# Per-batch LoRA conditioning, then a top-1 expert LoRA feed-forward with residual

A Trainium2 kernel in raw Bass, and a series of changes to it. Each change is traced through the code, then its result is given.

The kernel handles eight batches of 256 tokens and 1024 features, holding the features on 128 partitions in eight blocks. Setup multiplies the selected `A` factors by `W_up` and by the expert and gate rows, giving `p_map` and `u_map`. Then for each batch the tensor engine forms the rank-16 projection in `part_ps`, the expert projections and gate differences in `uzd_ps`, and pairwise votes in `count_ps`. The vector engine keeps the winning expert's rows in `v`, the tensor engine forms the output in `y_ps`, and the vector engine adds it into `x_sb`, which is stored. Each engine runs its own program, and named semaphores order every handover, with `b % 2` buffers for `u_part`, `uz`, `wins` and `v`.

## The reference

~~~python
import numpy as np
import jax
import jax.numpy as jnp
def _softmax(x, axis=-1):
    return jax.nn.softmax(x, axis=axis)
def _gelu(x):
    return jax.nn.gelu(x, approximate=True)
def _silu(x):
    return jax.nn.silu(x)
def _sigmoid(x):
    return jax.nn.sigmoid(x)
def _layernorm(x, axis=-1, eps=1e-05):
    m = jnp.mean(x, axis=axis, keepdims=True)
    v = jnp.var(x, axis=axis, keepdims=True)
    return (x - m) / jnp.sqrt(v + eps)
def _scatter_add(tgt, idx, src, axis=0):
    return tgt.at[idx].add(src)
def _segment_sum(src, seg, n):
    return jax.ops.segment_sum(src, seg, n)
kernel_name = 'mk_adaln_ffn_d1_seqx_r4_6d2b28'
def setup_inputs(seed: int=0):
    np.random.seed(seed)
    _w = jnp.asarray
    def _rec_inputs():
        import jax
        import jax.numpy as jnp
        _rk = jax.random.key(seed)
        x = -0.000125 + 0.9999 * jax.random.normal(jax.random.fold_in(_rk, 1), (8, 256, 1024), jnp.float32)
        _lenS = 256 - jax.random.randint(jax.random.fold_in(_rk, 7), (8,), 0, max(1, 256 // 4) + 1, jnp.int32)
        _lenS2 = 256 - jax.random.randint(jax.random.fold_in(_rk, 8), (8,), 0, max(1, 256 // 4) + 1, jnp.int32)
        itok_B_3_7 = jax.random.randint(jax.random.fold_in(_rk, 11), (8,), 3, 8, jnp.int32)
        return (x, itok_B_3_7)
    x, itok_B_3_7 = _rec_inputs()
    def _L0_cond_setup():
        import jax, jax.numpy as jnp
        import numpy as np
        RANK = 16
        ALPHA = 16.0
        SCALING = ALPHA / RANK
        N_ADAPTERS = 8
        IN_F = 1024
        OUT_F = 1024
        BATCH = 4
        SEQ = 512
        key = jax.random.key(seed)
        kx, ka, kb, ki = jax.random.split(key, 4)
        x = jax.random.normal(kx, (BATCH, SEQ, IN_F), dtype=jnp.float32)
        A = jax.random.normal(ka, (N_ADAPTERS, OUT_F, RANK), dtype=jnp.float32) * 0.02
        B = jax.random.normal(kb, (N_ADAPTERS, RANK, IN_F), dtype=jnp.float32) * 0.02
        adapter_ids = jax.random.randint(ki, (BATCH,), 0, N_ADAPTERS, dtype=jnp.int32)
        return {'x': x, 'A': A, 'B': B, 'adapter_ids': adapter_ids}
    _L0_cond_all = _L0_cond_setup()
    _L0_cond_in = {k: v for k, v in _L0_cond_all.items() if k in ('A', 'B')}
    del _L0_cond_all
    def _L0_ffn_setup():
        import jax, jax.numpy as jnp
        import numpy as np
        NUM_EXPERTS = 4
        HIDDEN = 1024
        RANK = 8
        ALPHA = 8.0
        SCALE = ALPHA / RANK
        key = jax.random.key(seed)
        ks = jax.random.split(key, 6)
        B, T, H, E, R = (4, 1024, HIDDEN, NUM_EXPERTS, RANK)
        x = jax.random.normal(ks[0], (B, T, H), dtype=jnp.float32)
        W_up = jax.random.normal(ks[1], (H, H), dtype=jnp.float32) / np.sqrt(H)
        gate_w = jax.random.normal(ks[2], (E, H), dtype=jnp.float32) / np.sqrt(H)
        expert_bias = jnp.zeros((E,), dtype=jnp.float32)
        lora_A = jax.random.normal(ks[3], (E, R, H), dtype=jnp.float32) / np.sqrt(H)
        lora_B = jax.random.normal(ks[4], (E, H, R), dtype=jnp.float32) * 0.01
        return {'x': x, 'W_up': W_up, 'gate_w': gate_w, 'expert_bias': expert_bias, 'lora_A': lora_A, 'lora_B': lora_B}
    _L0_ffn_all = _L0_ffn_setup()
    _L0_ffn_in = {k: v for k, v in _L0_ffn_all.items() if k in ('W_up', 'gate_w', 'expert_bias', 'lora_A', 'lora_B')}
    del _L0_ffn_all
    return {'x': x, 'itok_B_3_7': itok_B_3_7, 'L0_cond_A': _L0_cond_in['A'], 'L0_cond_B': _L0_cond_in['B'], 'L0_ffn_W_up': _L0_ffn_in['W_up'], 'L0_ffn_gate_w': _L0_ffn_in['gate_w'], 'L0_ffn_expert_bias': _L0_ffn_in['expert_bias'], 'L0_ffn_lora_A': _L0_ffn_in['lora_A'], 'L0_ffn_lora_B': _L0_ffn_in['lora_B']}
def reference(x, itok_B_3_7, L0_cond_A, L0_cond_B, L0_ffn_W_up, L0_ffn_gate_w, L0_ffn_expert_bias, L0_ffn_lora_A, L0_ffn_lora_B):
    import jax
    import jax.numpy as jnp
    def _L0_cond_ref(x, A, B, adapter_ids):
        import jax, jax.numpy as jnp
        import numpy as np
        RANK = 16
        ALPHA = 16.0
        SCALING = ALPHA / RANK
        N_ADAPTERS = 8
        IN_F = 1024
        OUT_F = 1024
        BATCH = 4
        SEQ = 512
        B_sel = B[adapter_ids]
        A_sel = A[adapter_ids]
        Bx = jnp.einsum('bni,bri->bnr', x, B_sel)
        out = jnp.einsum('bnr,bor->bno', Bx, A_sel)
        return out * SCALING
    def _L0_ffn_ref(x, W_up, gate_w, expert_bias, lora_A, lora_B):
        import jax, jax.numpy as jnp
        import numpy as np
        NUM_EXPERTS = 4
        HIDDEN = 1024
        RANK = 8
        ALPHA = 8.0
        SCALE = ALPHA / RANK
        B, T, H = x.shape
        E = gate_w.shape[0]
        x_flat = x.reshape(-1, H)
        logits = x_flat @ gate_w.T + expert_bias
        top1 = jnp.argmax(logits, axis=-1)
        one_hot = jax.nn.one_hot(top1, E, dtype=x_flat.dtype)
        base_out = jnp.einsum('bth,oh->bto', x, W_up)
        z = jnp.einsum('nh,erh->ner', x_flat, lora_A)
        d = jnp.einsum('ner,ehr->neh', z, lora_B) * SCALE
        delta = jnp.einsum('neh,ne->nh', d, one_hot)
        return base_out + delta.reshape(B, T, H)
    x = x + _L0_ffn_ref(_L0_cond_ref(x, L0_cond_A, L0_cond_B, itok_B_3_7), L0_ffn_W_up, L0_ffn_gate_w, L0_ffn_expert_bias, L0_ffn_lora_A, L0_ffn_lora_B)
    return x
_drawn_inputs = setup_inputs
def setup_inputs(seed=0):
    import zlib
    import numpy as np
    out = dict(_drawn_inputs(seed))
    spreads = {'L0_ffn_expert_bias': (0.0, 0.8)}
    factors = {'L0_ffn_gate_w': 8.0, 'L0_ffn_lora_A': 8.0, 'L0_ffn_lora_B': 8.0}
    for name, (base, spread) in spreads.items():
        noise = np.random.default_rng([zlib.crc32(name.encode()), seed]).standard_normal(out[name].shape)
        drawn = base * np.exp(spread * noise) if base else spread * noise
        out[name] = jnp.asarray(drawn.astype(out[name].dtype))
    for name, factor in factors.items():
        out[name] = (out[name] * factor).astype(out[name].dtype)
    return out
~~~

## The kernel

This version passes the check below.

~~~python
from contextlib import ExitStack
import concourse.bass as bass
from concourse import mybir
F32 = mybir.dt.float32
BF16 = mybir.dt.bfloat16
ALU = mybir.AluOpType
P = 128
Q = 32
BANK = 512
def adaln_ffn(nc, x, ids, cond_a, cond_b, w_up, lora_a_gate, lora_b, bias_pairs, pair_votes,
              votes_needed, out):
    NB, _, KB, T = x.shape
    NA, _, _, R = cond_a.shape
    H = w_up.shape[3]
    ER = lora_b.shape[0]
    E = lora_a_gate.shape[2] - ER
    NPAIR = E * (E - 1) // 2
    G = ER + NPAIR
    NP2 = NB // 2
    WCH = w_up.shape[0]
    WK = KB // WCH
    HALF = H // 2
    assert 2 * R == Q and ER == Q and 4 * Q == P and KB == 8 and NB * R == P and HALF == BANK
    assert 2 * T == BANK
    with ExitStack() as ctx:
        def sb(name, shape, dt=F32):
            return ctx.enter_context(nc.sbuf_tensor(name, shape, dt))
        def sem(name):
            return ctx.enter_context(nc.semaphore(name))
        x_sb = sb("x_sb", [P, NB, KB * T])
        w_sb = sb("w_sb", [P, WCH, WK, H])
        a_raw = sb("a_raw", [P, NB, KB, R])
        a_sel = sb("a_sel", [P, KB, NB, R])
        b_sel = sb("b_sel", [P, NB, KB, R])
        b_pad = sb("b_pad", [P, NB, KB, Q])
        lg_sb = sb("lg_sb", [P, KB, ER + E])
        spread = sb("spread", [P, NP2, P // Q, Q])
        g_sb = sb("g_sb", [P, ER + E])
        g_rows = sb("g_rows", [P, G])
        u_map = sb("u_map", [P, NP2, Q + G])
        p_map = sb("p_map", [P, NP2, BANK])
        bias_sb = sb("bias_sb", [P, 2])
        margin = sb("margin", [P, 1])
        votes32 = sb("votes32", [P, P])
        votes = sb("votes", [P, P], BF16)
        needed = sb("needed", [P, 1])
        u_part = sb("u_part", [P, 2, T])
        uz = sb("uz", [P, 2, T])
        wins = sb("wins", [P, 2, T], BF16)
        v = sb("v", [P, 2, T])
        y_ps = ctx.enter_context(nc.psum_tensor("y_ps", [P, 2, 2, BANK], F32))
        part_ps = ctx.enter_context(nc.psum_tensor("part_ps", [P, BANK], F32))
        uzd_ps = ctx.enter_context(nc.psum_tensor("uzd_ps", [P, BANK], F32))
        count_ps = ctx.enter_context(nc.psum_tensor("count_ps", [P, BANK], F32))
        setup_ps = ctx.enter_context(nc.psum_tensor("setup_ps", [P, BANK], F32))
        x_loaded = [sem(f"x_loaded{b}") for b in range(NB)]
        w_loaded = [sem(f"w_loaded{c}") for c in range(WCH)]
        a_loaded = sem("a_loaded")
        b_loaded = sem("b_loaded")
        lg_loaded = sem("lg_loaded")
        lora_b_loaded = sem("lora_b_loaded")
        small_loaded = sem("small_loaded")
        stored = sem("stored")
        cleared = sem("cleared")
        eye_ready = sem("eye_ready")
        a_ready = sem("a_ready")
        b_padded = sem("b_padded")
        margin_ready = sem("margin_ready")
        votes_ready = sem("votes_ready")
        g_done = sem("g_done")
        g_copied = sem("g_copied")
        g_rows_ready = sem("g_rows_ready")
        u_map_done = sem("u_map_done")
        u_map_ready = sem("u_map_ready")
        lora_spread = sem("lora_spread")
        p_done = sem("p_done")
        p_low_ready = sem("p_low_ready")
        p_high_ready = sem("p_high_ready")
        parts_done = sem("parts_done")
        parts_copied = sem("parts_copied")
        uzd_done = sem("uzd_done")
        uz_copied = sem("uz_copied")
        wins_ready = sem("wins_ready")
        count_done = sem("count_done")
        v_ready = sem("v_ready")
        y_done = sem("y_done")
        y_added = sem("y_added")
        block = ctx.enter_context(nc.Block())
        @block.sync
        def _(sp):
            for c in range(WCH):
                sp.dma_start(w_sb[:, c], w_up[c]).then_inc(w_loaded[c], 16)
            for b in range(NB):
                sp.dma_start(x_sb[:, b], x[b]).then_inc(x_loaded[b], 16)
            for b in range(NB):
                sp.wait_ge(y_added, 2 * b + 2)
                sp.dma_start(out[b], x_sb[:, b]).then_inc(stored, 16)
            sp.wait_ge(stored, 16 * NB)
        @block.scalar
        def _(act):
            act.dma_start(lg_sb[:], lora_a_gate).then_inc(lg_loaded, 16)
            adapter = [act.value_load(ids[0:1, b:b + 1], min_val=0, max_val=NA - 1)
                       for b in range(NB)]
            for b in range(NB):
                act.dma_start(a_raw[:, b], cond_a[bass.ds(adapter[b], 1)]
                              .rearrange("a p k r -> (a p) k r")).then_inc(a_loaded, 16)
            for b in range(NB):
                act.dma_start(b_sel[:, b], cond_b[bass.ds(adapter[b], 1)]
                              .rearrange("a p k r -> (a p) k r")).then_inc(b_loaded, 16)
            act.dma_start(p_map[Q:2 * Q, 0], lora_b[:, 0:HALF]).then_inc(lora_b_loaded, 16)
            act.dma_start(p_map[3 * Q:P, 0], lora_b[:, HALF:H]).then_inc(lora_b_loaded, 16)
            act.dma_start(bias_sb[2 * Q:2 * Q + NPAIR], bias_pairs).then_inc(small_loaded, 16)
            act.dma_start(votes32[2 * Q:2 * Q + NPAIR], pair_votes).then_inc(small_loaded, 16)
            act.dma_start(needed[:], votes_needed).then_inc(small_loaded, 16)
            def copy_parts(b):
                act.wait_ge(parts_done, b + 1)
                if b >= 2:
                    act.wait_ge(uzd_done, b - 1)
                nc.scalar.copy(u_part[:, b % 2], part_ps[:, 0:T]).then_inc(parts_copied, 1)
            def copy_uz(b):
                act.wait_ge(uzd_done, b + 1)
                if b >= 2:
                    act.wait_ge(v_ready, b - 1)
                for half in range(2):
                    nc.scalar.copy(uz[2 * Q * half:2 * Q * (half + 1), b % 2],
                                   uzd_ps[0:2 * Q, 0:T]).then_inc(uz_copied, 1)
            act.wait_ge(lora_b_loaded, 32)
            for row in (Q, 3 * Q):
                nc.scalar.copy(p_map[row:row + Q, 1:NP2], p_map[row:row + Q, 0].unsqueeze(1)
                               .to_broadcast([Q, NP2 - 1, HALF])).then_inc(lora_spread, 1)
            act.wait_ge(p_done, 1)
            for j in range(NP2):
                nc.scalar.copy(p_map[0:Q, j], y_ps[Q * j:Q * (j + 1), 0, 0]).then_inc(p_low_ready, 1)
                if j == 0:
                    copy_parts(0)
                    copy_uz(0)
            for b in range(1, NB):
                copy_parts(b)
                copy_uz(b)
        @block.gpsimd
        def _(pool):
            nc.gpsimd.memset(b_pad[:], 0.0).then_inc(cleared, 1)
            nc.gpsimd.memset(spread[:], 0.0).then_inc(cleared, 1)
            nc.gpsimd.memset(u_map[:, :, 0:Q], 0.0).then_inc(cleared, 1)
            pool.wait_ge(cleared, 2)
            nc.gpsimd.affine_select(out=spread[:], in_=spread[:], compare_op=ALU.not_equal, fill=1.0,
                                    base=0, pattern=[[-Q, NP2], [0, P // Q], [-1, Q]],
                                    channel_multiplier=1).then_inc(eye_ready, 1)
            pool.wait_ge(cleared, 3)
            for c in range(P // Q):
                if c:
                    pool.wait_ge(eye_ready, 1 + c)
                nc.gpsimd.affine_select(out=u_map[:, :, 0:Q], in_=u_map[:, :, 0:Q],
                                        compare_op=ALU.not_equal, fill=1.0, base=-Q * c,
                                        pattern=[[0, NP2], [-1, Q]],
                                        channel_multiplier=1).then_inc(eye_ready, 1)
        @block.vector
        def _(dve):
            dve.wait_ge(a_loaded, 16 * NB)
            for half in range(2):
                ks = slice(KB // 2 * half, KB // 2 * (half + 1))
                nc.vector.tensor_copy(a_sel[:, ks].rearrange("p k b r -> p b k r"),
                                      a_raw[:, :, ks]).then_inc(a_ready, 1)
            dve.wait_ge(cleared, 1)
            dve.wait_ge(b_loaded, 16 * NB)
            for odd in range(2):
                nc.vector.tensor_copy(b_pad[:, odd::2, :, R * odd:R * (odd + 1)],
                                      b_sel[:, odd::2]).then_inc(b_padded, 1)
            rows = slice(2 * Q, 2 * Q + NPAIR)
            dve.wait_ge(small_loaded, 48)
            nc.vector.tensor_tensor(margin[rows], bias_sb[rows, 0:1], bias_sb[rows, 1:2],
                                    ALU.subtract).then_inc(margin_ready, 1)
            nc.vector.tensor_copy(votes[rows], votes32[rows]).then_inc(votes_ready, 1)
            dve.wait_ge(g_done, 1)
            nc.vector.tensor_copy(g_sb[:], setup_ps[:, 0:ER + E]).then_inc(g_copied, 1)
            dve.wait_ge(g_copied, 1)
            nc.vector.tensor_copy(g_rows[:, 0:ER], g_sb[:, 0:ER]).then_inc(g_rows_ready, 1)
            at = ER
            for e in range(E - 1):
                nc.vector.tensor_scalar(g_rows[:, at:at + E - 1 - e], g_sb[:, ER + e + 1:ER + E],
                                        g_sb[:, ER + e:ER + e + 1], None,
                                        ALU.subtract).then_inc(g_rows_ready, 1)
                at += E - 1 - e
            dve.wait_ge(u_map_done, 1)
            nc.vector.tensor_copy(u_map[:, :, Q:Q + G],
                                  setup_ps[:, 0:NP2 * G].rearrange("p (j g) -> p j g", j=NP2)
                                  ).then_inc(u_map_ready, 1)
            def find_wins(b):
                if b == 0:
                    dve.wait_ge(margin_ready, 1)
                dve.wait_ge(uzd_done, b + 1)
                if b >= 2:
                    dve.wait_ge(count_done, b - 1)
                nc.vector.tensor_scalar(wins[rows, b % 2], uzd_ps[rows, 0:T], margin[rows], None,
                                        ALU.is_le).then_inc(wins_ready, 1)
            def choose(b):
                dve.wait_ge(count_done, b + 1)
                dve.wait_ge(uz_copied, 2 * b + 2)
                if b >= 2:
                    dve.wait_ge(y_done, 2 * (b - 1))
                nc.vector.scalar_tensor_tensor(out=v[:, b % 2], in0=count_ps[:, 0:T],
                                               scalar=needed[:], in1=uz[:, b % 2],
                                               op0=ALU.is_ge, op1=ALU.mult).then_inc(v_ready, 1)
            def add_x(b, half):
                dve.wait_ge(y_done, 2 * b + half + 1)
                xs = x_sb[:, b].rearrange("p (h m n) -> p h m n", h=2, m=2)[:, :, half]
                nc.vector.tensor_tensor(xs, y_ps[:, half], xs, ALU.add).then_inc(y_added, 1)
            dve.wait_ge(p_done, 1)
            for j in range(NP2):
                nc.vector.tensor_copy(p_map[2 * Q:3 * Q, j],
                                      y_ps[Q * j:Q * (j + 1), 0, 1]).then_inc(p_high_ready, 1)
                if j == 0:
                    find_wins(0)
                    choose(0)
            for b in range(NB):
                add_x(b, 0)
                if b + 1 < NB:
                    find_wins(b + 1)
                    choose(b + 1)
                add_x(b, 1)
        @block.tensor
        def _(pe):
            pe.wait_ge(lg_loaded, 16)
            for k in range(KB):
                pe.wait_ge(a_ready, 2 * k // KB + 1)
                mm = nc.tensor.matmul(setup_ps[:, 0:ER + E], a_sel[:, k], lg_sb[:, k],
                                      start=(k == 0), stop=(k == KB - 1))
            mm.then_inc(g_done, 1)
            def multiply_w(c):
                pe.wait_ge(w_loaded[c], 16)
                for k in range(WK * c, WK * (c + 1)):
                    for half in range(2):
                        mm = nc.tensor.matmul(y_ps[:, 0, half], a_sel[:, k],
                                              w_sb[:, c, k % WK, HALF * half:HALF * (half + 1)],
                                              start=(k == 0), stop=(k == KB - 1))
                if c == WCH - 1:
                    mm.then_inc(p_done, 1)
            def spread_g():
                pe.wait_ge(g_rows_ready, E)
                pe.wait_ge(eye_ready, 1)
                for j in range(NP2):
                    mm = nc.tensor.matmul(setup_ps[:, G * j:G * (j + 1)],
                                          spread[:, j], g_rows[:], start=True, stop=True)
                mm.then_inc(u_map_done, 1)
            def multiply_b(b):
                if b == 0:
                    pe.wait_ge(b_padded, 2)
                else:
                    pe.wait_ge(parts_copied, b)
                pe.wait_ge(x_loaded[b], 16)
                for k in range(KB):
                    c = k % 4
                    mm = nc.tensor.matmul(part_ps[Q * c:Q * (c + 1), 0:T], b_pad[:, b, k],
                                          x_sb[:, b, T * k:T * (k + 1)],
                                          start=(k < 4), stop=(k >= 4))
                mm.then_inc(parts_done, 1)
            def make_uzd(b):
                pe.wait_ge(parts_copied, b + 1)
                if b == 0:
                    pe.wait_ge(u_map_ready, 1)
                    pe.wait_ge(eye_ready, 1 + P // Q)
                else:
                    pe.wait_ge(uz_copied, 2 * b)
                    pe.wait_ge(wins_ready, b)
                nc.tensor.matmul(uzd_ps[0:Q + G, 0:T], u_map[:, b // 2], u_part[:, b % 2],
                                 start=True, stop=True).then_inc(uzd_done, 1)
            def count_votes(b):
                pe.wait_ge(wins_ready, b + 1)
                if b == 0:
                    pe.wait_ge(votes_ready, 1)
                else:
                    pe.wait_ge(v_ready, b)
                nc.tensor.matmul(count_ps[:, 0:T], votes[2 * Q:2 * Q + NPAIR],
                                 wins[2 * Q:2 * Q + NPAIR, b % 2],
                                 start=True, stop=True).then_inc(count_done, 1)
            def make_y(b, half):
                if half == 0:
                    pe.wait_ge(v_ready, b + 1)
                    pe.wait_ge(p_low_ready, b // 2 + 1)
                    pe.wait_ge(p_high_ready, b // 2 + 1)
                    if b == 0:
                        pe.wait_ge(lora_b_loaded, 32)
                        pe.wait_ge(p_low_ready, NP2)
                        pe.wait_ge(p_high_ready, NP2)
                    if b == 2:
                        pe.wait_ge(lora_spread, 2)
                if b:
                    pe.wait_ge(y_added, 2 * (b - 1) + half + 1)
                for m in range(2):
                    for side in range(2):
                        rows = slice(2 * Q * side, 2 * Q * (side + 1))
                        o = P * (2 * half + m)
                        mm = nc.tensor.matmul(y_ps[:, half, side, T * m:T * (m + 1)],
                                              p_map[rows, b // 2, o:o + P], v[rows, b % 2],
                                              start=True, stop=True)
                mm.then_inc(y_done, 1)
            for c in range(WCH):
                multiply_w(c)
                if c == 0:
                    spread_g()
            multiply_b(0)
            make_uzd(0)
            count_votes(0)
            for b in range(NB):
                if b + 1 < NB:
                    multiply_b(b + 1)
                make_y(b, 0)
                if b + 1 < NB:
                    make_uzd(b + 1)
                make_y(b, 1)
                if b + 1 < NB:
                    count_votes(b + 1)
def kernel(x, itok_B_3_7, L0_cond_A, L0_cond_B, L0_ffn_W_up, L0_ffn_gate_w, L0_ffn_expert_bias,
           L0_ffn_lora_A, L0_ffn_lora_B):
    import numpy as np
    import concourse.bacc as bacc
    from concourse.bass_utils import run_bass_kernel_spmd
    x, ids = np.asarray(x), np.asarray(itok_B_3_7)
    A, B, W = np.asarray(L0_cond_A), np.asarray(L0_cond_B), np.asarray(L0_ffn_W_up)
    gate, bias = np.asarray(L0_ffn_gate_w), np.asarray(L0_ffn_expert_bias)
    lora_a, lora_b = np.asarray(L0_ffn_lora_A), np.asarray(L0_ffn_lora_B)
    NB, T, H = x.shape
    NA, _, R = A.shape
    E, RL, _ = lora_a.shape
    KB, WCH = H // P, 4
    first = [e for e in range(E) for f in range(e + 1, E)]
    second = [f for e in range(E) for f in range(e + 1, E)]
    votes = np.zeros((len(first), P), np.float32)
    needed = np.zeros((P, 1), np.float32)
    for side in (Q, 3 * Q):
        for e in range(E):
            cols = slice(side + RL * e, side + RL * (e + 1))
            needed[cols] = E - 1 - e
            for n, (a, b) in enumerate(zip(first, second)):
                votes[n, cols] = (a == e) * 1.0 - (b == e) * 1.0
    arrays = {
        "x": x.reshape(NB, T, KB, P).transpose(0, 3, 2, 1),
        "ids": ids.reshape(1, NB),
        "cond_a": A.reshape(NA, KB, P, R).transpose(0, 2, 1, 3),
        "cond_b": B.reshape(NA, R, KB, P).transpose(0, 3, 2, 1),
        "w_up": W.reshape(H, WCH, KB // WCH, P).transpose(1, 3, 2, 0),
        "lora_a_gate": np.concatenate([lora_a.reshape(E * RL, H), gate]).reshape(E * RL + E, KB, P)
        .transpose(2, 1, 0),
        "lora_b": lora_b.transpose(0, 2, 1).reshape(E * RL, H),
        "bias_pairs": np.stack([bias[first], bias[second]], axis=1),
        "pair_votes": votes,
        "votes_needed": needed,
    }
    nc = bacc.Bacc("TRN2", target_bir_lowering=False, num_devices=1)
    arrays = {f"in_{name}": np.ascontiguousarray(a) for name, a in arrays.items()}
    ins = [nc.dram_tensor(name, a.shape, mybir.dt.from_np(a.dtype), kind="ExternalInput").ap()
           for name, a in arrays.items()]
    y = nc.dram_tensor("out_y", (NB, P, KB, T), F32, kind="ExternalOutput").ap()
    adaln_ffn(nc, *ins, y)
    r = run_bass_kernel_spmd(nc, [arrays], core_ids=[0])
    return np.ascontiguousarray(r.results[0]["out_y"].transpose(0, 3, 2, 1)).reshape(NB, T, H)
~~~

## The check

Each version is built for the chip and then run in the instruction-level simulator with its race detector on. The run must end, and the outputs must be finite and agree with the reference within bounds. A version can fail by a data race (a PSUM bank conflict among them), a semaphore race, a deadlock, NaN or inf, wrong values, a read of memory that it has not written, or a refusal by the build. The simulator fills memory that was never written with NaN and refuses most reads of bytes that still belong to an earlier tile.

## Change 1, to the kernel above

~~~diff
--- before.py
+++ after.py
@@ -279,7 +279,6 @@
                     pe.wait_ge(p_low_ready, b // 2 + 1)
                     pe.wait_ge(p_high_ready, b // 2 + 1)
                     if b == 0:
-                        pe.wait_ge(lora_b_loaded, 32)
                         pe.wait_ge(p_low_ready, NP2)
                         pe.wait_ge(p_high_ready, NP2)
                     if b == 2:
~~~

The change removes `pe.wait_ge(lora_b_loaded, 32)` from the `b == 0` branch of `make_y`, leaving the waits on `p_low_ready` and `p_high_ready`. Two things are to be checked: whether the remaining waits order both `lora_b` loads into `p_map[:, 0]` before the tensor engine reads them, and whether every `p_low_ready` increment follows the scalar engine's own wait on `lora_b_loaded`.

The scalar queue issues two loads into slice 0, `p_map[Q:2 * Q, 0]` and `p_map[3 * Q:P, 0]`, each adding 16 to `lora_b_loaded`. The Trainium skill's page "DMA: Bandwidth & Descriptors" states that only a DMA's full 16 means its data has landed, so 32 takes both loads complete. `make_y(0, 0)` reads `p_map[rows, b // 2, o:o + P]` on rows 0:64 and 64:128, which include both loaded groups, and it still executes `pe.wait_ge(p_low_ready, NP2)` with `NP2` equal to 4.

The four `p_low_ready` increments come from the `for j in range(NP2)` copies on the scalar engine. Above that loop, on the same queue, stand `act.wait_ge(lora_b_loaded, 32)`, the two broadcast copies and `act.wait_ge(p_done, 1)`. The copy for `j == 0` cannot issue until the first of these waits has passed, so even one `p_low_ready` increment implies 32.

The chain is therefore loads, scalar wait, copies, `p_low_ready`, matmul. Batch 1 reads slice 0 further down the same tensor program, behind that wait.

Verdict: it passes the check.

Result: the version passed the check.

## Change 2, to the kernel above

~~~diff
--- before.py
+++ after.py
@@ -10,7 +10,8 @@
 def adaln_ffn(nc, x, ids, cond_a, cond_b, w_up, lora_a_gate, lora_b, bias_pairs, pair_votes,
               votes_needed, out):
     NB, _, KB, T = x.shape
-    NA, _, _, R = cond_a.shape
+    NA = cond_a.shape[1]
+    R = cond_a.shape[2] // KB
     H = w_up.shape[3]
     ER = lora_b.shape[0]
     E = lora_a_gate.shape[2] - ER
@@ -29,9 +30,9 @@
             return ctx.enter_context(nc.semaphore(name))
         x_sb = sb("x_sb", [P, NB, KB * T])
         w_sb = sb("w_sb", [P, WCH, WK, H])
-        a_raw = sb("a_raw", [P, NB, KB, R])
+        a_all = sb("a_all", [P, NA, KB * R])
+        b_all = sb("b_all", [P, NA, KB * R])
         a_sel = sb("a_sel", [P, KB, NB, R])
-        b_sel = sb("b_sel", [P, NB, KB, R])
         b_pad = sb("b_pad", [P, NB, KB, Q])
         lg_sb = sb("lg_sb", [P, KB, ER + E])
         spread = sb("spread", [P, NP2, P // Q, Q])
@@ -88,8 +89,11 @@
         block = ctx.enter_context(nc.Block())
         @block.sync
         def _(sp):
+            sp.dma_start(a_all[:], cond_a).then_inc(a_loaded, 16)
             for c in range(WCH):
                 sp.dma_start(w_sb[:, c], w_up[c]).then_inc(w_loaded[c], 16)
+                if c == 0:
+                    sp.dma_start(b_all[:], cond_b).then_inc(b_loaded, 16)
             for b in range(NB):
                 sp.dma_start(x_sb[:, b], x[b]).then_inc(x_loaded[b], 16)
             for b in range(NB):
@@ -99,14 +103,6 @@
         @block.scalar
         def _(act):
             act.dma_start(lg_sb[:], lora_a_gate).then_inc(lg_loaded, 16)
-            adapter = [act.value_load(ids[0:1, b:b + 1], min_val=0, max_val=NA - 1)
-                       for b in range(NB)]
-            for b in range(NB):
-                act.dma_start(a_raw[:, b], cond_a[bass.ds(adapter[b], 1)]
-                              .rearrange("a p k r -> (a p) k r")).then_inc(a_loaded, 16)
-            for b in range(NB):
-                act.dma_start(b_sel[:, b], cond_b[bass.ds(adapter[b], 1)]
-                              .rearrange("a p k r -> (a p) k r")).then_inc(b_loaded, 16)
             act.dma_start(p_map[Q:2 * Q, 0], lora_b[:, 0:HALF]).then_inc(lora_b_loaded, 16)
             act.dma_start(p_map[3 * Q:P, 0], lora_b[:, HALF:H]).then_inc(lora_b_loaded, 16)
             act.dma_start(bias_sb[2 * Q:2 * Q + NPAIR], bias_pairs).then_inc(small_loaded, 16)
@@ -124,6 +120,15 @@
                 for half in range(2):
                     nc.scalar.copy(uz[2 * Q * half:2 * Q * (half + 1), b % 2],
                                    uzd_ps[0:2 * Q, 0:T]).then_inc(uz_copied, 1)
+            adapter = [act.value_load(ids[0:1, b:b + 1], min_val=0, max_val=NA - 1)
+                       for b in range(NB)]
+            act.wait_ge(cleared, 1)
+            act.wait_ge(b_loaded, 16)
+            for b in range(NB):
+                at = R * (b % 2)
+                nc.scalar.copy(b_pad[:, b, :, at:at + R],
+                               b_all[:, bass.ds(adapter[b], 1)]
+                               .rearrange("p a (k r) -> p (a k) r", k=KB)).then_inc(b_padded, 1)
             act.wait_ge(lora_b_loaded, 32)
             for row in (Q, 3 * Q):
                 nc.scalar.copy(p_map[row:row + Q, 1:NP2], p_map[row:row + Q, 0].unsqueeze(1)
@@ -156,16 +161,13 @@
                                         channel_multiplier=1).then_inc(eye_ready, 1)
         @block.vector
         def _(dve):
-            dve.wait_ge(a_loaded, 16 * NB)
-            for half in range(2):
-                ks = slice(KB // 2 * half, KB // 2 * (half + 1))
-                nc.vector.tensor_copy(a_sel[:, ks].rearrange("p k b r -> p b k r"),
-                                      a_raw[:, :, ks]).then_inc(a_ready, 1)
-            dve.wait_ge(cleared, 1)
-            dve.wait_ge(b_loaded, 16 * NB)
-            for odd in range(2):
-                nc.vector.tensor_copy(b_pad[:, odd::2, :, R * odd:R * (odd + 1)],
-                                      b_sel[:, odd::2]).then_inc(b_padded, 1)
+            adapter = [dve.value_load(ids[0:1, b:b + 1], min_val=0, max_val=NA - 1)
+                       for b in range(NB)]
+            dve.wait_ge(a_loaded, 16)
+            for b in range(NB):
+                nc.vector.tensor_copy(a_sel[:, :, b],
+                                      a_all[:, bass.ds(adapter[b], 1)]
+                                      .rearrange("p a (k r) -> p (a k) r", k=KB)).then_inc(a_ready, 1)
             rows = slice(2 * Q, 2 * Q + NPAIR)
             dve.wait_ge(small_loaded, 48)
             nc.vector.tensor_tensor(margin[rows], bias_sb[rows, 0:1], bias_sb[rows, 1:2],
@@ -221,8 +223,8 @@
         @block.tensor
         def _(pe):
             pe.wait_ge(lg_loaded, 16)
+            pe.wait_ge(a_ready, NB)
             for k in range(KB):
-                pe.wait_ge(a_ready, 2 * k // KB + 1)
                 mm = nc.tensor.matmul(setup_ps[:, 0:ER + E], a_sel[:, k], lg_sb[:, k],
                                       start=(k == 0), stop=(k == KB - 1))
             mm.then_inc(g_done, 1)
@@ -336,8 +338,8 @@
     arrays = {
         "x": x.reshape(NB, T, KB, P).transpose(0, 3, 2, 1),
         "ids": ids.reshape(1, NB),
-        "cond_a": A.reshape(NA, KB, P, R).transpose(0, 2, 1, 3),
-        "cond_b": B.reshape(NA, R, KB, P).transpose(0, 3, 2, 1),
+        "cond_a": A.reshape(NA, KB, P, R).transpose(2, 0, 1, 3).reshape(P, NA, KB * R),
+        "cond_b": B.reshape(NA, R, KB, P).transpose(3, 0, 2, 1).reshape(P, NA, KB * R),
         "w_up": W.reshape(H, WCH, KB // WCH, P).transpose(1, 3, 2, 0),
         "lora_a_gate": np.concatenate([lora_a.reshape(E * RL, H), gate]).reshape(E * RL + E, KB, P)
         .transpose(2, 1, 0),
~~~

The change loads every adapter into `a_all` and `b_all` and selects by register on the vector and scalar engines, writing `a_sel` and `b_pad` per batch. Two things are to be checked: whether `b_padded` at 2 and the later `parts_copied` waits cover every `b_pad` slice `multiply_b` reads, and whether the new `cond_a` and `cond_b` layouts match the `(k r)` views copied from.

Eight scalar copies, b = 0 to 7, each add one to `b_padded`, after `act.wait_ge(cleared, 1)` and `act.wait_ge(b_loaded, 16)`. `multiply_b(0)` reads `b_pad[:, 0, k]`; a count of 2 means the copies for b = 0 and 1 are complete. From b = 1, `multiply_b(b)` waits for `parts_copied` at b, which `copy_parts` raises below all eight copies on the scalar queue. The Trainium skill's page "PSUM — Partial Sum Buffer" states that this queue is strict FIFO, so the first `parts_copied` follows all eight copies, and slices 1 to 7 are written before they are read.

`A.reshape(NA, KB, P, R).transpose(2, 0, 1, 3)` is (128, 8, 8, 16), flattened to (128, 8, 128) with column k * 16 + r. `B` under `transpose(3, 0, 2, 1)` has the same axes. The view `"p a (k r) -> p (a k) r"` is [128, 8, 16] with rank innermost, the shape of both destinations. `NA` is 8 and `R` is 128 // 8 = 16, so the assertions hold. `pe.wait_ge(a_ready, NB)` takes all eight `a_sel` copies.

Verdict: it passes the check.

Result: the version passed the check.

## Change 3, on top of change 1

~~~diff
--- before.py
+++ after.py
@@ -124,10 +124,6 @@
                 for half in range(2):
                     nc.scalar.copy(uz[2 * Q * half:2 * Q * (half + 1), b % 2],
                                    uzd_ps[0:2 * Q, 0:T]).then_inc(uz_copied, 1)
-            act.wait_ge(lora_b_loaded, 32)
-            for row in (Q, 3 * Q):
-                nc.scalar.copy(p_map[row:row + Q, 1:NP2], p_map[row:row + Q, 0].unsqueeze(1)
-                               .to_broadcast([Q, NP2 - 1, HALF])).then_inc(lora_spread, 1)
             act.wait_ge(p_done, 1)
             for j in range(NP2):
                 nc.scalar.copy(p_map[0:Q, j], y_ps[Q * j:Q * (j + 1), 0, 0]).then_inc(p_low_ready, 1)
@@ -154,6 +150,11 @@
                                         compare_op=ALU.not_equal, fill=1.0, base=-Q * c,
                                         pattern=[[0, NP2], [-1, Q]],
                                         channel_multiplier=1).then_inc(eye_ready, 1)
+            pool.wait_ge(lora_b_loaded, 32)
+            for j in range(1, NP2):
+                for row in (Q, 3 * Q):
+                    nc.gpsimd.tensor_copy(p_map[row:row + Q, j],
+                                          p_map[row:row + Q, 0]).then_inc(lora_spread, 1)
         @block.vector
         def _(dve):
             dve.wait_ge(a_loaded, 16 * NB)
@@ -282,7 +283,7 @@
                         pe.wait_ge(p_low_ready, NP2)
                         pe.wait_ge(p_high_ready, NP2)
                     if b == 2:
-                        pe.wait_ge(lora_spread, 2)
+                        pe.wait_ge(lora_spread, 2 * (NP2 - 1))
                 if b:
                     pe.wait_ge(y_added, 2 * (b - 1) + half + 1)
                 for m in range(2):
~~~

The change moves the copies of the `lora_b` rows across `p_map` from the scalar engine to GpSimd, with one `lora_spread` increment per slice and row group. Two things are to be checked: whether the reads of `p_map[:, 0]` in `make_y(0, 0)` are ordered after the loads counted by `lora_b_loaded`, and whether `lora_spread` at `2 * (NP2 - 1)` covers every copied slice read from `b == 2` on.

`make_y(0, 0)` reads `p_map[rows, b // 2, o:o + P]`, including both loaded row groups of slice 0. It waits on `v_ready`, `p_low_ready` and `p_high_ready`; `lora_spread` enters only at `b == 2`. The scalar engine's `p_low_ready` copies no longer follow a wait on `lora_b_loaded`. The six copies make six increments, and `2 * (NP2 - 1)` is 6, so slices 1 to 3 are covered.

A fault comes earlier, on the GpSimd queue. The last `affine_select`, c = 3, spans all 128 partitions and raises `eye_ready` from 4 to 5. The next wait, `pool.wait_ge(lora_b_loaded, 32)`, counts only loads; then rows 32:64 are copied. The Trainium skill's "GPSIMD Engine Reference" states that consecutive Pool instructions are no barrier between Q7 cores.

Counted from an instruction's start, core k serves its partitions 16k to 16k + 15, so core 2 reads 32–47 for the select, which starts at 0, and core 0 reads them for the copy, which starts at 32; two cores may read the same sixteen partitions at once: a race. Behind the selects the copy waits only for the two loads, while `make_y(0, 0)` stands behind sixteen `multiply_w` matmuls, so this race is met before those reads.

Verdict: it fails with a data race.

Result: the version failed with a data race.

~~~text
RaceCondition: Serialization hazard (Pool instruction with Q7 core 2 reading SBUF partitions 32-47 then Pool instruction with Q7 core 0 reading SBUF partitions 32-47): the earlier instruction is Pool instruction #13 and engine Pool is only synchronized with Pool instructions through #12 when the current instruction issues; two Q7 cores both reading, or both writing, the same 16 SBUF partitions at the same time can corrupt data and hang the Pool engine (seen on trn2 hardware). Make the Pool engine wait for the earlier instruction's completion before it issues the current one.
Earlier instruction:
[cut]
~~~

## Change 4, on top of change 2

~~~diff
--- before.py
+++ after.py
@@ -246,7 +246,7 @@
                 mm.then_inc(u_map_done, 1)
             def multiply_b(b):
                 if b == 0:
-                    pe.wait_ge(b_padded, 2)
+                    pe.wait_ge(b_padded, NB)
                 else:
                     pe.wait_ge(parts_copied, b)
                 pe.wait_ge(x_loaded[b], 16)
~~~

The change raises the `b_padded` threshold that `multiply_b(0)` waits for from 2 to `NB`. Two things are to be checked: whether the scalar engine makes `NB` increments of `b_padded` before any wait of its own that depends on `multiply_b(0)`, and whether that threshold together with the `parts_copied` waits orders every `b_pad` copy before the matmul that reads it.

On the scalar queue `act.wait_ge(cleared, 1)` and `act.wait_ge(b_loaded, 16)` precede the eight copies that carry `.then_inc(b_padded, 1)`. The first `cleared` increment comes from the `b_pad` memset, the first GpSimd instruction. The 16 on `b_loaded` comes from `sp.dma_start(b_all[:], cond_b)`, issued on the sync queue ahead of that queue's first wait. The first scalar wait that needs `multiply_b(0)` is `act.wait_ge(parts_done, b + 1)` in `copy_parts(0)`, which lies below the copies. `act.wait_ge(p_done, 1)` also lies below them, and `p_done` comes from `multiply_w`, ahead of `multiply_b(0)` on the tensor queue. So `b_padded` reaches `NB`, 8, with no circle.

A count of 8 from eight single increments means all eight copies are complete, covering `b_pad[:, b, :, at:at + R]` for b = 0 to 7. `multiply_b(0)` passes that wait before its first matmul, and `multiply_b(1)` to `multiply_b(7)` come later in the same tensor program. Their `parts_copied` waits at b additionally hold each reuse of `part_ps` until `copy_parts(b - 1)` has read it.

Verdict: it passes the check.

Result: the version passed the check.
